# A change to a kernel

A Trainium2 kernel in raw Bass. Each change is traced through the code before it is run; then its result is given, and at the end why.

## The inputs

From the reference program:

~~~python
kernel_name = 'mk_xattn_ffn_d1_seqx_r4_72a2ea'
~~~

The reference program's inputs, by name, type and shape:

~~~text
x: float32 [32, 128, 256]
ctx_1024: float32 [32, 128, 256]
L0_xattn_igate_kernel: float32 [768, 4]
L0_xattn_igate_bias: float32 [4]
L0_xattn_fgate_kernel: float32 [768, 4]
L0_xattn_fgate_bias: float32 [4]
L0_xattn_outnorm_scale: float32 [256]
L0_ffn_router_w: float32 [8, 256]
L0_ffn_w1: float32 [8, 256, 1024]
L0_ffn_w2: float32 [8, 1024, 256]
~~~

## The kernel

This version passes the check below. Parts that the changes do not touch are left out, as marked.

~~~python
from contextlib import ExitStack
import numpy as np
import concourse.bass as bass
from concourse import mybir
ALU = mybir.AluOpType
ACT = mybir.ActivationFunctionType
AX = mybir.AxisListType
F32, F16, BF16, I32 = mybir.dt.float32, mybir.dt.float16, mybir.dt.bfloat16, mybir.dt.int32
P = 128
NB, S, D = 32, 128, 256
NH, DH = 4, 64
NE, HID = 8, 1024
G = 4
NG = NB // G
NT = NB * S
CK = D // P
MK = HID // P
R = G * NH
GC = 2 * NH
ROW = D + 4
REGION = NT + P
RING = 3
VW = DH + 2
# ... lines 24 to 29 left out
W1, W2 = CK * HID, MK * D
EPS = 1e-5
NEG = -1e30
SPLIT = {-1: (0,), 0: (1, 2), 1: (3,), 2: (4,), 3: (5,), 4: (6,), 5: (7,)}
LATE = (-2, -1, 1)
BEATS = {7: 8, 8: 8, 9: 8}
# ... lines 36 to 50 left out
C_F32 = C_RB + NH
B_IDENT = 0
B_MASK = B_IDENT + P
B_TRI = B_MASK + NH * P
# ... lines 55 to 57 left out
def after(eng, sem, value):
    if isinstance(value, int) and value <= 0:
        return
    eng.wait_ge(sem, value)
def apart(eng, sem):
    eng.sem_inc(sem, 1)
def build(nc, x, ctx_t, gate_w_in, gate_b_in, gamma, rw_t, w1, w2, cf, cb, pad_rows, out):
    with ExitStack() as stack:
# ... lines 66 to 84 left out
        gam = sb("gam", [P, D])
        rw_all = sb("rw_all", [P, CK * NE + WIDE])
        rwT = rw_all[:, 0:CK * NE].rearrange("p (j n) -> p j n", j=CK)
        mhalf = sb("mhalf", [P, R])
        xa = sb("xa", [P, NB, D])
        kT = [sb(f"kT{p}", [P, G, CK, P]) for p in range(3)]
        vt_all = [sb(f"vt{p}", [P, R * VW + WIDE - VW]) for p in range(2)]
        vt = [v[:, 0:R * VW].rearrange("p (b h d) -> p b h d", b=G, h=NH) for v in vt_all]
# ... lines 93 to 97 left out
        xn = sb("xn", [P, G, D])
        qT = [sb(f"qT{p}", [P, G, CK, P]) for p in range(2)]
        gsb = sb("gsb", [P, G, GC])
        ga = sb("ga", [P, G, NH])
        ge = sb("ge", [P, G, NH])
        gl_ = sb("gl_", [P, G, NH])
        lf = sb("lf", [P, G, NH])
        csb = sb("csb", [P, G, NH])
# ... lines 106 to 108 left out
        rM = sb("rM", [P, NH, P])
        mm_ = sb("mm", [P, G, NH])
        en = [sb(f"en{p}", [P, R]) for p in range(2)]
        dt_ = [sb(f"dt{i}", [P, 2, 512]) for i in range(2)]
        ct = [sb(f"ct{i}", [P, 2, 512]) for i in range(2)]
        u = sb("u", [P, R, VW])
        sq = sb("sq", [P, R, DH])
        ss = sb("ss", [P, R])
        n0 = sb("n0", [P, R])
        n1 = sb("n1", [P, R])
        n2 = sb("n2", [P, R])
        hv = sb("hv", [P, R])
        hl = sb("hl", [P, R])
        hr0 = sb("hr0", [P, R])
        hra = sb("hra", [P, R])
        hrs = sb("hrs", [P, R])
        hn = sb("hn", [P, G, D])
# ... lines 126 to 172 left out
        xT = [free[:, D * i:D * (i + 1)].bitcast(F16).rearrange("p (j n) -> p j n", j=2 * CK) for i in range(RING)]
        yc = free[:, D * RING:D * (RING + 1)]
        gf = [free[:, 4 * D + 512 * a:4 * D + 512 * (a + 1)] for a in range(2)]
        gh, gl = ([[free[:, 8 * D + (4 * i + 2 * q + a) * D:8 * D + (4 * i + 2 * q + a + 1) * D].bitcast(F16)
# ... lines 177 to 179 left out
        yc = free[:, D * RING:D * (RING + 1)]
        yo = [sb(f"yo{i}", [P, D])[:, :] for i in range(OUT)]
        dst = [sb(f"dst{i}", [P, 1], I32) for i in range(OUT)]
        bank = [ps(f"bank{i}", [P, 512]) for i in range(8)]
# ... lines 184 to 189 left out
        VO = 512 - (NH - 1) * VW - WIDE
        CS = SB[:, 0:R]
# ... lines 192 to 201 left out
        s_gws = sem("gate_weights_summed")
        s_prep = sem("prepared_by_vector")
        s_prepg = sem("prepared_by_pool")
        s_x = [sem(f"x_loaded{g}") for g in range(NG)]
# ... lines 206 to 221 left out
        s_lf = sem("gate_log_forget")
        s_csp = sem("gate_cumsum")
        s_csb = sem("gate_cumsum_copied")
# ... lines 225 to 238 left out
        s_u = sem("pv_copied")
        s_sq = sem("pv_squared")
        s_ss = sem("pv_sumsq")
        s_n = sem("normaliser_steps")
# ... lines 243 to 246 left out
        s_hn = sem("head_scaled")
        s_tg = sem("head_gamma")
        s_x1 = sem("x1_ready")
        s_x1o = [sem(f"x1_stored{g}") for g in range(NG)]
# ... lines 251 to 265 left out
        s_rank = sem("ranks_ready")
        s_sa = sem("slots_picked")
# ... lines 268 to 302 left out
        NN = 4
        def groups(step):
            def group(g):
                return g if 0 <= g < NG else None
            for t in range(-2, NG + 2):
# ... lines 308 to 328 left out
        def _(sp):
# ... lines 330 to 346 left out
            def store_x1(g):
                sp.wait_ge(s_x1, g + 1)
# ... lines 349 to 357 left out
            sp.dma_start(gam[:, :], gamma.rearrange("(o d) -> o d", o=1).to_broadcast([P, D])).then_inc(s_sml, 16)
# ... lines 359 to 402 left out
            def step(T, k, n, t, m, l):
                if k is not None and k > 1:
                    if T < min(STAGES):
                        load_k(k)
                    if k + 1 < NG and T < min(STAGES) - 1:
                        load_x(k + 1)
                    if T == min(STAGES) - 1:
                        for g in range(k + 1, NG):
# ... lines 411 to 423 left out
        def _(pe):
            pe.wait_ge(s_cst, 16)
            pe.wait_ge(s_gws, 1)
# ... lines 427 to 436 left out
                for b2 in range(2):
                    for j in range(CK):
                        mm = pe.transpose(o[:, (2 * b2 + j) * P:(2 * b2 + j + 1) * P],
                                          xn[:, 2 * h + b2, j * P:(j + 1) * P], ident)
                mm.then_inc(s_tq, 1)
            def gates(g):
                pe.wait_ge(s_k[g % 3], 16 * (g // 3 + 1))
                after(pe, s_lgc, g - 2)
                after(pe, s_sa, g - 3)
                for b in range(G):
                    pe.wait_ge(s_qk, 2 * g + b // 2 + 1)
                    for j in range(2 * CK):
                        left = qT[g % 2][:, b, j, :] if j < CK else kT[g % 3][:, b, j - CK, :]
                        mm = pe.matmul(SB[:, SFO + b * GC:SFO + b * GC + WIDE], left,
                                       gate_all[:, j * GC:j * GC + WIDE],
                                       start=(j == 0), stop=(j == 2 * CK - 1), skip_group_check=True)
                mm.then_inc(s_gt, 1)
            def centre(g):
                for h in range(2):
                    o = turn_bank(t_bank(g - 1, h), (s_vc, 2 * g + h + 1))
                    for b2 in range(2):
                        for j in range(CK):
                            mm = pe.matmul(o[:, (2 * b2 + j) * P:(2 * b2 + j + 1) * P], kT[g % 3][:, 2 * h + b2, j, :],
                                           cst[:, C_CEN:C_CEN + P], start=True, stop=True)
                    mm.then_inc(s_cen, 1)
            def cumsum(g):
                pe.wait_ge(s_lf, g + 1)
                if g - 1 >= min(BEATS):
                    pe.wait_ge(s_u, 4 * (g - 1) + 1)
                    pe.wait_ge(s_sq, 4 * (g - 1) + 1)
                pe.matmul(CS, tri, lf[:, :, :], start=True, stop=True).then_inc(s_csp, 1)
            def decay_turn(g):
                pe.wait_ge(s_ax, g + 1)
                o = turn_bank(TB, (s_scan, g + 1), (s_lA, g + 1))
                pe.transpose(o[:, 0:P], at[:, :, :].rearrange("p b j -> p (b j)"), ident).then_inc(s_lt, 1)
            def max_turn(g):
                pe.wait_ge(s_scan, g + 1)
                o = turn_bank(t_bank(g - 1, 1), (s_mm, g + 1))
                pe.transpose(o[:, 0:P], ms[:, :], ident).then_inc(s_mt, 1)
            def logd(g, h):
                after(pe, s_dt, 4 * g + 2 * h)
                if h == 0:
                    after(pe, s_gf, 2 * first_beat(g))
                    after(pe, s_gh, 2 * first_beat(g))
                    pe.wait_ge(s_lA, g + 1)
                    pe.wait_ge(s_rM, g + 1)
                for b2 in range(2):
                    pe.matmul(DB[b2][:, :], cbf[:, B_IDENT:B_IDENT + P], cbf[:, B_MASK:B_MASK + NH * P],
                              start=True, stop=False)
                for b2 in range(2):
                    r0 = 32 * (2 * h + b2)
                    pe.matmul(DB[b2][:, :], lA[r0:r0 + 32, :], rM[r0:r0 + 32, :, :],
                              start=False, stop=True).then_inc(s_d, 1)
            def scores(g, h):
                if h == 0:
                    after(pe, s_u, 4 * g)
# ... lines 493 to 495 left out
                for b2 in range(2):
                    b = 2 * h + b2
                    for hp in range(2):
                        for par in range(2):
                            rows_ = slice(DH * par, DH * par + DH)
# ... lines 501 to 504 left out
            def values(g, b):
                pe.wait_ge(s_ct, 4 * g + 2 * (b // 2) + 2)
                if b == 0:
                    pe.wait_ge(s_vc, 2 * g + 2)
                    if g < min(BEATS):
                        after(pe, s_u, 4 * g - 2)
                        after(pe, s_sq, 4 * g - 2)
                    else:
                        pe.wait_ge(s_gb, min(g + 2, NG))
                        after(pe, s_lgc, g - 1)
                if b == 1:
                    if g >= min(BEATS):
                        pe.wait_ge(s_csb, min(g + 2, NG))
                    pe.wait_ge(s_u, 4 * g + 1)
                    pe.wait_ge(s_sq, 4 * g + 1)
                o = v_bank(g, b)[:, VO if b < 2 and g >= min(BEATS) else 0:]
                for h4 in range(NH):
                    c0 = (2 * (b % 2) + h4 // 2) * P
                    v0 = (NH * b + h4) * VW
                    mm = pe.matmul(o[:, h4 * VW:h4 * VW + WIDE], ct[b // 2][:, h4 % 2, c0:c0 + P],
                                   vt_all[g % 2][:, v0:v0 + WIDE], start=True, stop=True, skip_group_check=True)
                mm.then_inc(s_pv, 1)
            def router_turn(g, h):
                pe.wait_ge(s_xn2, 2 * g + h + 1)
                o = turn_bank(t_bank(g + 1, h), (s_rTc, 2 * g + h + 1))
                for b2 in range(2):
                    for j in range(CK):
                        mm = pe.transpose(o[:, (2 * b2 + j) * P:(2 * b2 + j + 1) * P],
                                          rowb[g % 2][:, 2 * h + b2, j * P:(j + 1) * P], ident)
                mm.then_inc(s_rt, 1)
            def logits(g):
                if g == 0:
                    pe.wait_ge(s_sml, N_SML)
                after(pe, s_sa, g)
                pe.wait_ge(s_csb, min(g + 3, NG))
                if g + 1 >= min(BEATS):
                    pe.wait_ge(s_u, 4 * min(g + 1, NG - 1) + 2)
                    pe.wait_ge(s_sq, 4 * min(g + 1, NG - 1) + 2)
                after(pe, s_nc, sum(T < g + 2 for T in STAGES))
                for b in range(G):
                    pe.wait_ge(s_rTc, 2 * g + b // 2 + 1)
                    for j in range(CK):
                        mm = pe.matmul(SB[:, LGO + b * NE:LGO + b * NE + WIDE], rT[:, b, j, :],
                                       rw_all[:, j * NE:j * NE + WIDE],
                                       start=(j == 0), stop=(j == CK - 1), skip_group_check=True)
# ... lines 550 to 556 stand in the diff
                    pe.wait_ge(s_sq, 4 * (g + 2) + 2)
                q = msk[g % 2]
                pe.matmul(RK, tri_h, q[:, 1:G + 1, :], start=True, stop=False, skip_group_check=True)
                for n in range(G):
                    mm = pe.matmul(RK[:, n * NE:], ones_h, q[:, 0:G - n, :], start=False,
                                   stop=(n == G - 1), skip_group_check=True)
                mm.then_inc(s_rank, 1)
            def counts(g):
                pe.wait_ge(s_cum, g + 1)
                pe.wait_ge(s_sa, g + 1)
                pe.matmul(CN, ones_h, msk[(g + 1) % 2][:, 0, :], start=True, stop=True).then_inc(s_cnt, 1)
            def tile_turn(i, k, it):
                pe.wait_ge(s_xr[k], 16 * (it + 1))
                if isinstance(i, int):
                    o = turn_bank(TB, (s_xtc, i + 1))
                else:
                    pe.wait_ge(s_xtc, i)
                    o = TB
                for j in range(CK):
                    mm = pe.transpose(o[:, j * P:(j + 1) * P], xrow[k][:, j * P:(j + 1) * P], ident)
                mm.then_inc(s_xtp, 1)
            def hidden(i, k, it, a):
                if a == 0:
                    pe.wait_ge(s_wr1[k], 16 * PIECES * (it + 1))
                    pe.wait_ge(s_xtc, i + 1)
                    if isinstance(i, int):
                        for T in BEATS:
                            if i == first_beat(T):
                                pe.wait_ge(s_dt, 4 * min(T + 1, NG))
                after(pe, s_gf, 2 * i + a - 1)
                after(pe, s_gh, 2 * i + a - 1)
                for m4 in range(4):
                    m = 4 * a + m4
                    o = HB[a][:, m4 * P:(m4 + 1) * P]
                    for c in range(CK):
                        hi = wring[:, k, c * HID + m * P:c * HID + (m + 1) * P]
                        lo = wring[:, k, W1 + c * HID + m * P:W1 + c * HID + (m + 1) * P]
                        pe.matmul(o, hi, xT[k][:, c, :], start=(c == 0), stop=False)
# ... lines 595 to 597 left out
            def output(i, k, o, it, a):
# ... lines 599 to 602 left out
                if a == 0:
                    after(pe, s_yo, i - 1)
                    if isinstance(i, int) and i < 2:
                        pe.wait_ge(s_u, 4 * min(BEATS) - 2)
                        pe.wait_ge(s_sq, 4 * min(BEATS) - 2)
                        pe.wait_ge(s_rTc, 2 * (min(BEATS) - 1))
                        pe.wait_ge(s_mm, min(min(BEATS) + 1, NG))
                Y = YB[o % 2]
                for m4 in range(4):
                    w = 2 * W1 + (4 * a + m4) * 2 * D
                    pe.matmul(Y[:, 0:2 * D], gh[o % 2][a][:, m4, :], wring[:, k, w:w + 2 * D],
                              start=(a == 0 and m4 == 0), stop=False, skip_group_check=True)
                    mm = pe.matmul(Y[:, D:2 * D], gl[o % 2][a][:, m4, :], wring[:, k, w:w + D],
# ... lines 616 to 629 left out
            def step(T, k, n, t, m, l):
                if t is not None:
                    if t == 0:
                        pe.wait_ge(s_cbf, 16)
                    logd(t, 0)
                if n is not None:
                    turn(n, 0)
                if l is not None:
                    logits(l)
                if t is not None:
                    scores(t, 0)
                if n is not None:
                    turn(n, 1)
                if t is not None:
                    logd(t, 1)
                if n is not None:
                    gates(n)
                if t is not None:
                    scores(t, 1)
                if n is not None and T in BEATS:
                    centre(n)
                if T == min(BEATS):
                    for b in range(G):
                        values(t, b)
                    tile_turn(0, 0, 0)
                quarters(T, part, 0, 1)
# ... lines 656 to 661 stand in the diff
                    cumsum(n)
                quarters(T, part, 3, 5)
                if t is not None and T not in BEATS:
                    values(t, 1)
                quarters(T, part, 5, 6)
# ... lines 667 to 673 stand in the diff
                    values(t, 2)
                if n is not None:
                    max_turn(n)
                if T in STAGES:
                    counts(l)
                quarters(T, part, 10, 14)
                if t is not None and T not in BEATS:
                    values(t, 3)
                quarters(T, part, 14, 19)
                if m is not None:
                    router_turn(m, 0)
                quarters(T, part, 19, 23)
                if m is not None:
                    router_turn(m, 1)
                quarters(T, part, 23, 32)
            groups(step)
            rest(pe, part)
            last = (TILES - 1, (TILES - 1) % RING, (TILES - 1) % OUT, (TILES - 1) // RING)
            output(*last, 0)
            output(*last, 1)
        @block.scalar
        def _(act):
            act.preload_act_table_set("natural_log_exp_and_others")
            def x_norm(g):
                act.wait_ge(s_nm1, g + 1)
# ... lines 699 to 703 left out
            def x1_norm(g, h):
# ... lines 705 to 707 left out
                for b in (2 * h, 2 * h + 1):
                    ins = act.activation(rowb[g % 2][:, b, 0:D], xa[:, G * g + b, :], ACT.Identity,
# ... lines 710 to 717 left out
            def log_sigmoid(g):
                act.wait_ge(s_gb, g + 1)
                act.activation(ga[:, :, :], gsb[:, :, NH:2 * NH], ACT.Abs).then_inc(s_ga, 1)
                act.wait_ge(s_ga, g + 1)
                act.activation(ge[:, :, :], ga[:, :, :], ACT.Exp, scale=-1.0).then_inc(s_ge, 1)
                act.wait_ge(s_ge, g + 1)
                after(act, s_lf, g)
                act.activation(gl_[:, :, :], ge[:, :, :], ACT.Ln, bias=1.0).then_inc(s_gl, 1)
            def rows_left(g):
                if g == 0:
                    act.wait_ge(s_cst, 16)
                act.wait_ge(s_scan, g + 1)
                after(act, s_d, 4 * g)
                act.activation(lA[:, :], TB[:, 0:P], ACT.Identity, bias=cst[:, C_LB:C_LB + 1],
                               scale=cst[:, C_LA:C_LA + 1]).then_inc(s_lA, 1)
            def floor(g):
                act.wait_ge(s_mm, g + 1)
                after(act, s_n, NN * (g - 1))
                act.activation(en[g % 2][:, :], mm_[:, :, :].rearrange("p b h -> p (b h)"), ACT.Exp, scale=-1.0
                               ).then_inc(s_en, 1)
            def decay(g, b):
                act.wait_ge(s_d, 4 * g + b + 1)
                after(act, s_ct, 4 * (g - 1) + 2 * (b // 2) + 2)
                act.activation(dt_[b // 2][:, :, (b % 2) * 2 * P:(b % 2 + 1) * 2 * P],
# ... lines 742 to 749 stand in the diff
                act.activation(u[:, NH * b:NH * (b + 1), :], hd, ACT.Copy).then_inc(s_u, 1)
                act.activation(sq[:, NH * b:NH * (b + 1), :], hd[:, :, 0:DH], ACT.Square,
                               scale=(DH * EPS) ** -0.5).then_inc(s_sq, 1)
            def head_root(g):
                act.wait_ge(s_n, NN * (g + 1))
                act.activation(hl[:, :], hv[:, :], ACT.Ln).then_inc(s_hl, 1)
                act.wait_ge(s_hl, g + 1)
                after(act, s_hrs, g)
                act.activation(hr0[:, :], hl[:, :], ACT.Exp, scale=-0.5).then_inc(s_hr0, 1)
            def centred(g, h):
                act.wait_ge(s_cen, 2 * g + h + 1)
                after(act, s_pv, 4 * (g - 1))
                act.activation(vt[g % 2][:, 2 * h:2 * h + 2, :, 0:DH],
                               t_bank(g - 1, h)[:, :].rearrange("p (b h d) -> p b h d", b=2, h=NH), ACT.Copy
                               ).then_inc(s_vc, 1)
            def weights_high(e):
                p = e % 2
                act.wait_ge(s_wst[p], 32 * (e // 2 + 1))
                after(act, s_wo[p], 16 * (e // 2))
                act.activation(wcv[p][:, 0:W1], wst[p][:, 0:W1], ACT.Copy, scale=WSCALE).then_inc(s_wh1, 1)
                act.activation(wcv[p][:, 2 * W1:].rearrange("p (m k n) -> p m k n", m=MK, k=2)[:, :, 0, :],
                               wst[p][:, W1:W1 + W2].rearrange("p (m n) -> p m n", m=MK), ACT.Copy, scale=WSCALE
                               ).then_inc(s_wh2, 1)
            def router_turned(g, h):
# ... lines 774 to 785 left out
            def store_x1(g):
                act.wait_ge(s_x1, g + 1)
# ... lines 788 to 802 left out
            def cross(i, o):
# ... lines 804 to 806 left out
                act.activation(yc, YB[o % 2][:, D:2 * D], ACT.Copy, scale=cw[o][:, :]).then_inc(s_yc, 1)
# ... lines 808 to 898 left out
        def _(dve):
            w8 = cst[:, C_W8:C_W8 + NE].unsqueeze(1).to_broadcast([P, G, NE])
            def spread(t):
                return t.unsqueeze(2).to_broadcast([P, G, NE])
# ... lines 903 to 910 left out
                    dve.bn_aggr(mv1[:, b, :], st1[:, b, :]).then_inc(s_mv1, 1)
            def x_shift(g):
                dve.wait_ge(s_rs1, g + 1)
                after(dve, s_xn, g)
                dve.scalar_tensor_tensor(nm1[:, :], mv1[:, :, 0], -1.0, rs1[:, :], ALU.mult, ALU.mult
                                         ).then_inc(s_nm1, 1)
            def x1_stats(g, b):
                dve.wait_ge(s_x1, g + 1)
                dve.bn_stats(st2[:, b, :], xa[:, G * g + b, :]).then_inc(s_bn2, 1)
            def x1_moments(g, b):
                if b == 0:
                    after(dve, s_ve2, g)
                dve.wait_ge(s_bn2, G * g + b + 1)
                dve.bn_aggr(mv2[:, b, :], st2[:, b, :]).then_inc(s_mv2, 1)
            def x1_shift(g):
                dve.wait_ge(s_rs2, g + 1)
                after(dve, s_xn2, 2 * g)
                dve.scalar_tensor_tensor(nm2[:, :], mv2[:, :, 0], -1.0, rs2[:, :], ALU.mult, ALU.mult
                                         ).then_inc(s_nm2, 1)
            def head_newton(g):
                dve.wait_ge(s_hr0, g + 1)
                dve.scalar_tensor_tensor(hra[:, :], hv[:, :], -0.5, hr0[:, :], ALU.mult, ALU.mult).then_inc(s_hra, 1)
                dve.wait_ge(s_hra, 2 * g + 1)
                dve.tensor_tensor(hl[:, :], hra[:, :], hr0[:, :], ALU.mult).then_inc(s_hra, 1)
                dve.wait_ge(s_hra, 2 * g + 2)
# ... lines 936 to 949 stand in the diff
                dve.wait_ge(s_kq, 2 * g + h + 1)
                dve.wait_ge(s_dt, 4 * g + 2 * h + 2)
                after(dve, s_pv, 4 * (g - 1) + 2 * h + 2)
                dve.scalar_tensor_tensor(ct[h][:, par, :], KB[par][:, :], DH ** -0.5, dt_[h][:, par, :],
                                         ALU.mult, ALU.mult).then_inc(s_ct, 1)
            def weights_low(e, half):
                p = e % 2
                if half == 1:
                    return weights_low_2(e, p)
                dve.wait_ge(s_wh1, e + 1)
                dve.scalar_tensor_tensor(wcv[p][:, W1:2 * W1], wst[p][:, 0:W1], WSCALE, wcv[p][:, 0:W1],
                                         ALU.mult, ALU.subtract).then_inc(s_wl1, 1)
            def weights_low_2(e, p):
                dve.wait_ge(s_wh2, e + 1)
                v = wcv[p][:, 2 * W1:].rearrange("p (m k n) -> p m k n", m=MK, k=2)
                dve.scalar_tensor_tensor(v[:, :, 1, :], wst[p][:, W1:W1 + W2].rearrange("p (m n) -> p m n", m=MK),
                                         WSCALE, v[:, :, 0, :], ALU.mult, ALU.subtract).then_inc(s_wl2, 1)
            def gates_biased(g):
                dve.wait_ge(s_gt, g + 1)
                after(dve, s_ga, g)
                dve.tensor_tensor(gsb[:, :, :], SF.rearrange("p (b j) -> p b j", b=G), gate_b[:, :, :], ALU.add
                                  ).then_inc(s_gb, 1)
            def log_forget(g):
                dve.wait_ge(s_gb, g + 1)
                dve.wait_ge(s_gl, g + 1)
                after(dve, s_csp, g)
                dve.scalar_tensor_tensor(lf[:, :, :], gsb[:, :, NH:2 * NH], 0.0, gl_[:, :, :], ALU.min, ALU.subtract
                                         ).then_inc(s_lf, 1)
            def decay_in(g):
# ... lines 979 to 981 left out
                dve.tensor_tensor(at[:, :, 0:2 * NH].rearrange("p b (k h) -> p b k h", k=2),
                                  gsb[:, :, 0:NH].unsqueeze(2).to_broadcast([P, G, 2, NH]),
                                  cs.unsqueeze(2).to_broadcast([P, G, 2, NH]), ALU.subtract).then_inc(s_ax, 1)
            def cumsum_copy(g):
                dve.wait_ge(s_csp, g + 1)
                dve.tensor_copy(csb[:, :, :], CS.rearrange("p (b h) -> p b h", b=G)).then_inc(s_csb, 1)
            def cummax(g):
                dve.wait_ge(s_lt, g + 1)
                after(dve, s_mt, g)
                dve.tensor_tensor_scan(ms[:, :], TB[:, 0:P], cst[:, C_MM:C_MM + 1].to_broadcast([P, P]), -3e38,
                                       ALU.max, ALU.mult).then_inc(s_scan, 1)
            def rows_right(g):
                dve.wait_ge(s_scan, g + 1)
                after(dve, s_d, 4 * g)
                dve.scalar_tensor_tensor(rM[:, :, :], ms[:, :].unsqueeze(1).to_broadcast([P, NH, P]),
                                         cst[:, C_RA:C_RA + 1],
                                         cst[:, C_RB:C_RB + NH].unsqueeze(2).to_broadcast([P, NH, P]),
                                         ALU.add, ALU.mult).then_inc(s_rM, 1)
            def max_token(g):
                dve.wait_ge(s_mt, g + 1)
                dve.wait_ge(s_csb, g + 1)
                after(dve, s_en, g)
                dve.tensor_tensor(mm_[:, :, :], t_bank(g - 1, 1)[:, 0:P].rearrange("p (b j) -> p b j", b=G)[:, :, NH:2 * NH],
                                  csb[:, :, :], ALU.add).then_inc(s_mm, 1)
            def router(g, j):
# ... lines 1007 to 1016 left out
                elif j == 3:
                    dve.wait_ge(s_r, r + 2)
                    dve.tensor_tensor(key[:, :, :], eq[:, :, :], w8, ALU.mult).then_inc(s_r, 1)
                elif j == 4:
                    dve.wait_ge(s_r, r + 3)
                    dve.wait_ge(s_sc[g % 2], 16 * (2 * G * (g // 2) + 1))
                    dve.reduce_max(rowb[g % 2][:, :, D + 3], key[:, :, :], AX.X).then_inc(s_r, 1)
                elif j == 5:
                    dve.wait_ge(s_r, r + 4)
                    dve.tensor_tensor(oh[:, 0, :, :], w8, spread(rowb[g % 2][:, :, D + 3]), ALU.is_equal).then_inc(s_r, 1)
                elif j == 6:
                    dve.wait_ge(s_r, r + 5)
                    dve.scalar_tensor_tensor(lg2[:, :, :], oh[:, 0, :, :], -3e38, lg[:, :, :], ALU.mult, ALU.add
# ... lines 1030 to 1038 left out
                elif j == 9:
                    dve.wait_ge(s_r, r + 8)
                    dve.tensor_tensor(key[:, :, :], eq[:, :, :], w8, ALU.mult).then_inc(s_r, 1)
# ... lines 1042 to 1057 left out
            def slots(g):
                dve.wait_ge(s_rank, g + 1)
                dve.tensor_tensor(sa[:, :, :, :].rearrange("p k b e -> p k (b e)"),
                                  oh[:, :, :, :].rearrange("p k b e -> p k (b e)"),
                                  RK.unsqueeze(1).to_broadcast([P, 2, G * NE]), ALU.mult).then_inc(s_sa, 1)
            def meta(g, j):
                if j == 0:
                    dve.wait_ge(s_e21, g + 1)
                    dve.tensor_scalar(den[:, :], e21[:, :], 1.0, WSCALE, ALU.add, ALU.mult).then_inc(s_me, 1)
                elif j == 1:
                    dve.wait_ge(s_sa, g + 1)
# ... lines 1069 to 1071 left out
                elif j == 2:
                    dve.wait_ge(s_me, NM * g + 2)
                    dve.reciprocal(c1[:, :], den[:, :]).then_inc(s_me, 1)
                    dve.tensor_copy(rowb[g % 2][:, :, D].bitcast(I32), cst[:, C_TOK + G * g:C_TOK + G * (g + 1)])
                elif j == 3:
                    dve.wait_ge(s_me, NM * g + 3)
                    dve.tensor_tensor(rowb[g % 2][:, :, D + 2], e21[:, :], c1[:, :], ALU.mult).then_inc(s_me, 1)
                elif j == 4:
                    dve.wait_ge(s_me, NM * g + 4)
                    dve.tensor_tensor(rowb[g % 2][:, :, D + 1], c1[:, :], rowb[g % 2][:, :, D + 2], ALU.subtract
                                      ).then_inc(s_meta, 1)
            def head_var(g, j):
                if j == 0:
                    dve.wait_ge(s_u, G * (g + 1))
                    dve.wait_ge(s_en, g + 1)
                    dve.scalar_tensor_tensor(n0[:, :], u[:, :, DH], -1.0, en[g % 2][:, :], ALU.mult, ALU.max
                                             ).then_inc(s_n, 1)
# ... lines 1089 to 1091 left out
                elif j == 2:
                    dve.wait_ge(s_n, NN * g + 1)
                    dve.tensor_tensor(n1[:, :], n0[:, :], u[:, :, DH], ALU.max).then_inc(s_n, 1)
                elif j == 3:
                    dve.wait_ge(s_n, NN * g + 2)
                    dve.scalar_tensor_tensor(n2[:, :], n1[:, :], 2e-6, n1[:, :], ALU.add, ALU.mult).then_inc(s_n, 1)
                elif j == 4:
                    dve.wait_ge(s_ss, g + 1)
                    dve.wait_ge(s_n, NN * g + 3)
                    after(dve, s_hrs, g)
                    dve.scalar_tensor_tensor(hv[:, :], ss[:, :], 1e-12, n2[:, :], ALU.add, ALU.add).then_inc(s_n, 1)
# ... lines 1103 to 1110 left out
            def list_counts(T):
# ... lines 1112 to 1118 left out
                link(dve.tensor_tensor(te3[:, :, :], ncnt[:, :].unsqueeze(2).to_broadcast([P, NE, NB]),
                                       cst[:, thr:thr + NB].unsqueeze(1).to_broadcast([P, NE, NB]),
# ... lines 1121 to 1124 left out
                link(dve.scalar_tensor_tensor(wt[:, :], av[:, :], -1.0, dd33[:, :], ALU.mult, ALU.add))
            def list_experts(T):
                j0, j1, n, last, q_b = listed(T)
                link(dve.tensor_tensor(le[:, 0:n, :], q_b.unsqueeze(2).to_broadcast([P, n, NE]),
                                       ctl[:, :].unsqueeze(1).to_broadcast([P, n, NE]), ALU.is_ge))
                link(dve.reduce_sum(idr[:, j0:j1], le[:, 0:n, :], AX.X))
                link(dve.tensor_tensor(lw[:, 0:n, :], le[:, 0:n, :], wt[:, :].unsqueeze(1).to_broadcast([P, n, NE]),
                                       ALU.mult))
                link(dve.reduce_sum(adr[:, j0:j1], lw[:, 0:n, :], AX.X))
            def list_rows(T):
# ... lines 1135 to 1137 left out
                link(dve.tensor_scalar(adr[:, j0:j1], ad2[:, j0:j1], float(SPARE // P), float(P), ALU.min, ALU.mult))
                link(dve.tensor_scalar(ekey[:, j0:j1], etab[:, j0:j1], -1.0, float(NE), ALU.mult, ALU.add))
# ... lines 1140 to 1152 left out
            def copies(i, k, o):
# ... lines 1154 to 1163 left out
                dve.tensor_scalar(cw0[:, :], xrow[k][:, D + 3:D + 4], key_i,
                                  xrow[k][:, D + 1:D + 2], ALU.is_equal, ALU.mult).then_inc(s_cw0, 1)
                dve.wait_ge(s_cw0, i + 1)
                after(dve, s_oa, 16 * (i - OUT + 1))
                dve.tensor_copy(dst[o][:, :], xrow[k][:, D:D + 1].bitcast(I32))
                dve.tensor_tensor(cw[o][:, :], cw0[:, :], xrow[k][:, D + 2:D + 3], ALU.add).then_inc(s_cw, 1)
# ... lines 1170 to 1175 left out
            def sum_up(i, o):
                dve.wait_ge(s_yc, i + 1)
                after(dve, s_oa, 16 * (i - OUT + 1))
                dve.scalar_tensor_tensor(yo[o], YB[o % 2][:, 0:D], cw[o][:, 0:1], yc, ALU.mult, ALU.add
# ... lines 1180 to 1197 left out
            dve.tensor_tensor(gate_w[:, CK:2 * CK, :], gate_w[:, CK:2 * CK, :], gate_w[:, 2 * CK:3 * CK, :], ALU.add
                              ).then_inc(s_gws, 1)
            x_moments(0)
            x_shift(0)
            x_stats(1)
            dve.wait_ge(s_cst, 16)
            dve.wait_ge(s_sml, N_SML)
            dve.wait_ge(s_cbf, 16)
            dve.tensor_copy(msk[0][:, 0, :], base_h).then_inc(s_gws, 1)
            dve.tensor_scalar(gam[:, :], gam[:, :], EPS ** -0.5, None, ALU.mult).then_inc(s_gws, 1)
            dve.wait_ge(s_gws, 3)
            def step(T, k, n, t, m, l):
                def if_k(f, *a):
                    if k is not None and k > 0:
                        f(k, *a)
                def if_n(f, *a):
                    if n is not None:
                        f(n, *a)
                def if_t(f, *a):
                    if t is not None:
                        f(t, *a)
                def if_m(f, *a):
                    if m is not None:
                        f(m, *a)
                def if_l(f, *a):
                    if l is not None:
                        f(l, *a)
# ... lines 1225 to 1231 stand in the diff
                    if_m(residual)
                    if_l(router, 3)
                    if_l(router, 4)
                    if_t(scores, 0, 1)
                    if_l(router, 5)
                    if_m(x1_stats, 0)
                    if_l(router, 6)
                    if_m(x1_stats, 1)
                    if_l(router, 7)
                    if_m(x1_stats, 2)
                    if_l(router, 8)
                    if_m(x1_stats, 3)
                    if_l(router, 9)
                    if_m(x1_moments, 0)
                    if_n(gates_biased)
                    if_l(router, 10)
                    if_m(x1_moments, 1)
                    if_m(x1_moments, 2)
                    if_l(router, 11)
                    if_m(x1_moments, 3)
                    if_l(router, 12)
                    if_t(scores, 1, 0)
                    if_l(router, 13)
                    if_t(scores, 1, 1)
                    if T == min(BEATS):
                        copies(0, 0, 0)
                        for j in (0, 2, 3, 1, 4):
                            if_t(head_var, j)
                    quarters(T, part, 0, 2)
                else:
                    for j in range(14):
                        if_l(router, j)
# ... lines 1264 to 1270 stand in the diff
                        if_m(x1_stats, b)
                    for b in range(G):
# ... lines 1273 to 1278 stand in the diff
                if_n(cumsum_copy)
# ... lines 1280 to 1300 stand in the diff
                if T in STAGES:
                    list_counts(T)
                quarters(T, part, 14, 16)
                if T in STAGES:
                    list_experts(T)
                quarters(T, part, 16, 18)
                for e in low_now:
                    weights_low(e, 1)
                if T not in BEATS:
                    for j in (0, 2, 3, 1, 4):
                        if_t(head_var, j)
                quarters(T, part, 18, 20)
                if T + 3 < NG:
                    x_stats(T + 3)
                if t is not None and T not in BEATS:
                    head_newton(t)
                if T in STAGES:
                    list_rows(T)
                quarters(T, part, 20, 32)
                for e in SPLIT.get(T, ())[len(low_now):]:
                    weights_low(e, 0)
                    weights_low(e, 1)
            groups(step)
            rest(dve, part)
            sum_up(TILES - 1, (TILES - 1) % OUT)
        @block.gpsimd
        def _(pool):
            for p in range(2):
                pool.memset(vt[p][:, :, :, DH:VW], 1.0).then_inc(s_prepg, 1)
                pool.memset(vt_all[p][:, R * VW:], 0.0).then_inc(s_prepg, 1)
            pool.memset(mhalf[:, :], -0.5).then_inc(s_prepg, 2)
            pool.wait_ge(s_prepg, 6)
            def x_rstd(g):
                pool.wait_ge(s_mv1, G * (g + 1))
                pool.tensor_scalar(ve1[:, :], mv1[:, :, 1], EPS, None, ALU.add).then_inc(s_ve1, 1)
                pool.wait_ge(s_ve1, g + 1)
                after(pool, s_xn, g)
                after(pool, s_nm1, g)
                pool.tensor_tensor(rs1[:, :], ve1[:, :], mhalf[:, 0:G], ALU.pow).then_inc(s_rs1, 1)
            def x1_rstd(g):
                pool.wait_ge(s_mv2, G * (g + 1))
                pool.tensor_scalar(ve2[:, :], mv2[:, :, 1], EPS, None, ALU.add).then_inc(s_ve2, 1)
                pool.wait_ge(s_ve2, g + 1)
                after(pool, s_xn2, 2 * g)
                pool.tensor_tensor(rs2[:, :], ve2[:, :], mhalf[:, 0:G], ALU.pow).then_inc(s_rs2, 1)
            def head_rstd(g):
# ... lines 1347 to 1352 stand in the diff
                    pool.wait_ge(s_meta, g + 1)
                    pool.wait_ge(s_slot, g + 1)
                for k in range(2):
                    pool.indirect_dma_start(
                        out=rows[:, :], out_offset=bass.IndirectOffsetOnAxis(ap=slot[g % 2][:, k, b:b + 1], axis=0),
                        in_=rowb[g % 2][:, b, :], in_offset=None).then_inc(s_sc[g % 2], 16)
            x_rstd(0)
            def pad_spare():
                pool.wait_ge(s_prep, 16)
                pool.dma_start(rows[SPARE:SPARE + P, :], pad[:, :]).then_inc(s_sc[0], 16)
                pool.dma_start(out[NT:NT + P, :], pad[:, 0:D]).then_inc(s_sc[1], 16)
            stored = [0]
            def add(i, o):
                if isinstance(i, int):
                    for T, (j0, j1) in STAGES.items():
                        if j0 <= i:
                            while stored[0] <= T - 2:
                                pool.wait_ge(s_x1o[stored[0]], 16)
                                stored[0] += 1
                    if i == 0:
                        pool.wait_ge(s_sc[1], 16)
                pool.wait_ge(s_yo, i + 1)
                pool.wait_ge(s_cw, i + 1)
                if not (isinstance(i, int) and i == 0):
                    pool.wait_ge(s_oa, 16 * i)
                    apart(pool, s_apart["pool"])
                pool.indirect_dma_start(
                    out=out[:, :], out_offset=bass.IndirectOffsetOnAxis(ap=dst[o][:, 0:1], axis=0),
                    in_=yo[o], in_offset=None, compute_op=ALU.add).then_inc(s_oa, 16)
            def part(s, i, k, o, it):
                if s == 3 and not (isinstance(i, int) and i == 0):
                    add(i - 1, (o - 1) % OUT)
            def step(T, k, n, t, m, l):
                if l is not None and 0 < l and T not in BEATS:
                    pool.wait_ge(s_kq, 2 * t + 1)
                    scatter(l - 1, 3)
                if m is not None and T <= min(BEATS):
                    x1_rstd(m)
                quarters(T, part, 0, 5)
                if m is not None and T > min(BEATS):
                    x1_rstd(m)
                if k is not None and k > 0:
# ... lines 1395 to 1403 stand in the diff
                    pool.wait_ge(s_pv, 4 * t + 4)
                    pool.wait_ge(s_n, NN * (t + 1))
                    scatter(l, 2)
                    if T + 1 in BEATS:
                        scatter(l, 3)
                quarters(T, part, 9, 12)
                if l is not None and T in BEATS:
                    scatter(l, 1)
                quarters(T, part, 12, 15)
                if l is not None and T in BEATS:
                    scatter(l, 2)
                quarters(T, part, 15, 18)
                if l is not None and T in BEATS:
                    scatter(l, 3)
                quarters(T, part, 18, 32)
                if T == 0:
                    pad_spare()
            groups(step)
            while stored[0] < NG:
                pool.wait_ge(s_x1o[stored[0]], 16)
                stored[0] += 1
            rest(pool, part)
            add(TILES - 1, (TILES - 1) % OUT)
            pool.wait_ge(s_oa, 16 * TILES)
def constants():
# ... lines 1429 to 1432 left out
    cf[:, C_CEN:C_CEN + P] = np.eye(P) - (part[:, None] // DH == part[None] // DH) / DH
# ... lines 1434 to 1445 left out
    cf[:, C_LA] = row < NH
    cf[:, C_LB] = (row >= NH) & (row < 2 * NH)
    cf[:, C_MM] = (row >= NH) & (row < 2 * NH)
    cf[:, C_RA] = row < NH
    for h in range(NH):
        col = C_RB + 2 * (h % 2) + h // 2
        cf[row == h, col] = 1.0
        cf[row == NH + h, col] = -1.0
    cb = np.zeros((P, C_BF), np.float32)
    cb[:, B_IDENT:B_IDENT + P] = np.eye(P)
    cb[:, B_MASK:B_MASK + NH * P] = np.tile(np.where(part[None] < part[:, None], NEG, 0.0), (1, NH))
# ... lines 1457 to 1463 left out
    pad[:, D] = (NT + part).astype(np.int32).view(np.float32)
    return cf, cb, pad
def laid_out(inputs):
# ... lines 1467 to 1470 left out
    gw[:, :, 0:2 * NH] = gates.reshape(3 * CK, P, 2 * NH)
    gb = np.zeros((P, G, GC), np.float32)
    gb[:, :, 0:NH] = a["L0_xattn_igate_bias"]
    gb[:, :, NH:2 * NH] = a["L0_xattn_fgate_bias"]
# ... lines 1475 to 1486 left out
def kernel(**inputs):
# ... lines 1488 to 1495 left out
    out = nc.dram_tensor("out", (NT + P, D), F32, kind="ExternalOutput").ap()
    build(nc, *args, out)
    r = run_bass_kernel_spmd(nc, [arrays], core_ids=[0])
    return r.results[0]["out"][:NT].reshape(NB, S, D)
~~~

## The check

Each version is built for the chip and then run in the instruction-level simulator with its race detector on. The run must end, and the outputs must be finite and agree with the reference within bounds. A version can fail by a data race, a semaphore race, a deadlock, NaN or inf, wrong values, a read of memory that it has not written, or a refusal by the build. The simulator fills memory that was never written with NaN and refuses most reads of bytes that still belong to an earlier tile.

## Change 1, to the kernel above

~~~diff
--- before.py
+++ after.py
@@ -550,7 +550,7 @@
                 mm.then_inc(s_lg, 1)
             def ranks(g):
                 pe.wait_ge(s_msk, g + 1)
-                after(pe, s_csb, min(g + 4, NG))
+                after(pe, s_csb, min(g + 4, NG) if g + 2 in BEATS or g + 2 >= NG else g + 3)
                 pe.wait_ge(s_lgc, g + 1)
                 if min(BEATS) <= g + 2 < NG:
                     pe.wait_ge(s_u, 4 * (g + 2) + 2)
@@ -656,6 +656,8 @@
                 if t is not None and T not in BEATS:
                     values(t, 0)
                 quarters(T, part, 1, 3)
+                if l is not None and T < min(BEATS):
+                    ranks(l)
                 if n is not None and T not in BEATS:
                     centre(n)
                 if n is not None:
@@ -667,7 +669,7 @@
                 if n is not None:
                     decay_turn(n)
                 quarters(T, part, 6, 8)
-                if l is not None:
+                if l is not None and T >= min(BEATS):
                     ranks(l)
                 quarters(T, part, 8, 10)
                 if t is not None and T not in BEATS:
@@ -742,8 +744,9 @@
                                DB[b % 2][:, :].rearrange("p (a n) -> p a n", a=2), ACT.Exp).then_inc(s_dt, 1)
             def values(g, b):
                 act.wait_ge(s_pv, 4 * g + b + 1)
+                after(act, s_tg, G * (g - 1) + b + 1)
                 if b == 0:
-                    after(act, s_hn, g)
+                    after(act, s_n, NN * g)
                     after(act, s_ss, g)
                 v0 = VO if b < 2 and g >= min(BEATS) else 0
                 hd = v_bank(g, b)[:, v0:v0 + NH * VW].rearrange("p (h d) -> p h d", h=NH)
@@ -936,14 +939,12 @@
                 dve.scalar_tensor_tensor(hrs[:, :], hl[:, :], 1.5, hr0[:, :], ALU.add, ALU.mult).then_inc(s_hrs, 1)
             def head_norm(g):
                 dve.wait_ge(s_hrs, g + 1)
-                dve.tensor_tensor(hn[:, :, :].rearrange("p b (h d) -> p (b h) d", h=NH), u[:, :, 0:DH],
-                                  hrs[:, :].unsqueeze(2).to_broadcast([P, R, DH]), ALU.mult).then_inc(s_hn, 1)
-            def head_gamma(g):
+                dve.wait_ge(s_tg, G * (g + 1))
+                heads = hn[:, :, :].rearrange("p b (h d) -> p (b h) d", h=NH)
+                dve.tensor_tensor(heads, heads, hrs[:, :].unsqueeze(2).to_broadcast([P, R, DH]), ALU.mult
+                                  ).then_inc(s_hn, 1)
+            def residual(g):
                 dve.wait_ge(s_hn, g + 1)
-                dve.tensor_tensor(hn[:, :, :], hn[:, :, :], gam[:, :].unsqueeze(1).to_broadcast([P, G, D]),
-                                  ALU.mult).then_inc(s_tg, 1)
-            def residual(g):
-                dve.wait_ge(s_tg, g + 1)
                 xg = xa[:, G * g:G * (g + 1), :]
                 dve.tensor_tensor(xg, xg, hn[:, :, :], ALU.add).then_inc(s_x1, 1)
             def scores(g, h, par):
@@ -1225,7 +1226,6 @@
                 if T <= min(BEATS):
                     if_m(head_norm)
                     if_l(router, 0)
-                    if_m(head_gamma)
                     if_l(router, 1)
                     if_t(scores, 0, 0)
                     if_l(router, 2)
@@ -1264,7 +1264,6 @@
                     quarters(T, part, 0, 2)
                     if_m(head_norm)
                     quarters(T, part, 2, 3)
-                    if_m(head_gamma)
                     quarters(T, part, 3, 4)
                     if_m(residual)
                     for b in range(G):
@@ -1273,6 +1272,13 @@
                         if_m(x1_moments, b)
                     quarters(T, part, 4, 5)
                 if_n(log_forget)
+                if T < min(BEATS):
+                    if_l(meta, 0)
+                    if_l(slots)
+                    if_l(meta, 2)
+                    if_l(meta, 1)
+                    if_l(meta, 3)
+                    if_l(meta, 4)
                 if T <= min(BEATS):
                     quarters(T, part, 2, 5)
                 if_n(decay_in)
@@ -1280,21 +1286,26 @@
                 low_now = SPLIT.get(T, ())[:1] if T not in LATE else ()
                 for e in low_now:
                     weights_low(e, 0)
-                if_l(meta, 0)
+                if T >= min(BEATS):
+                    if_l(meta, 0)
                 if_k(x_moments)
                 quarters(T, part, 5, 7)
                 if_m(x1_shift)
                 quarters(T, part, 7, 8)
                 if_n(cummax)
                 quarters(T, part, 8, 9)
-                if_l(slots)
-                if_l(meta, 2)
+                if T >= min(BEATS):
+                    if_l(slots)
+                    if_l(meta, 2)
                 quarters(T, part, 9, 11)
-                if_l(meta, 1)
+                if T >= min(BEATS):
+                    if_l(meta, 1)
                 if_n(rows_right)
-                if_l(meta, 3)
+                if T >= min(BEATS):
+                    if_l(meta, 3)
                 if_k(x_shift)
-                if_l(meta, 4)
+                if T >= min(BEATS):
+                    if_l(meta, 4)
                 quarters(T, part, 11, 13)
                 if_n(max_token)
                 quarters(T, part, 13, 14)
@@ -1347,6 +1358,15 @@
                 pool.wait_ge(s_n, NN * (g + 1))
                 after(pool, s_hn, g)
                 pool.tensor_tensor(hrs[:, :], hv[:, :], mhalf[:, :], ALU.pow).then_inc(s_hrs, 1)
+            def head_gamma(g, b):
+                if g == 0 and b == 0:
+                    pool.wait_ge(s_gws, 3)
+                pool.wait_ge(s_u, G * g + b + 1)
+                if b == 0:
+                    after(pool, s_x1, g)
+                pool.tensor_tensor(hn[:, b, :].rearrange("p (h d) -> p h d", h=NH),
+                                   u[:, NH * b:NH * (b + 1), 0:DH],
+                                   gam[:, :].rearrange("p (h d) -> p h d", h=NH), ALU.mult).then_inc(s_tg, 1)
             def scatter(g, b):
                 if b == 0:
                     pool.wait_ge(s_xn2, 2 * (g + 1))
@@ -1395,9 +1415,19 @@
                     x_rstd(k)
                 if t is not None and T in BEATS:
                     head_rstd(t)
+                if t is not None:
+                    head_gamma(t, 0)
+                    if T in BEATS:
+                        head_gamma(t, 1)
+                        head_gamma(t, 2)
+                        head_gamma(t, 3)
                 quarters(T, part, 5, 9)
                 if l is not None:
                     scatter(l, 0)
+                if t is not None and T not in BEATS:
+                    head_gamma(t, 1)
+                    head_gamma(t, 2)
+                    head_gamma(t, 3)
                 if l is not None and T not in BEATS:
                     pool.wait_ge(s_pv, 4 * t + 3)
                     scatter(l, 1)
~~~

### Trace

1. Hunks in order.
   - PE `ranks(g)`: the `s_csb` threshold becomes `g + 3`, except where `g + 2` is in BEATS or at least NG.
   - PE step: for `T < 7`, `ranks(l)` moves ahead of `centre(n)` and `cumsum(n)`. The old place stays for `T >= 7`.
   - ACT `values`: gains a wait on `s_tg`, and `s_hn >= g` becomes `s_n >= NN*g`. Buffer `u`.
   - DVE `head_norm`: in place on `hn`, after `s_tg`. DVE `head_gamma` and its two calls go, and `residual` waits `s_hn` only.
   - DVE step: for `T < 7`, `meta` and `slots` move to just after `log_forget(n)`. Buffers RK, `sa`, `rowb`.
   - Pool: new `head_gamma(g, b)` reads `u` and `gam`, writes `hn`, counts `s_tg` by 4 per group. Calls are added to the Pool step.

2. Step indices. The body of `groups` is left out. `ranks(l)` had `g + 4` on `s_csb`, and it followed `cumsum(n)` and the BEATS test `g + 2`. `logits` uses `g + 3`. These fit k=T+2, n=T+1, t=T, m=T-1, l=T-2. At T=2: n=3, t=2, m=1, l=0. At T=6: n=7, t=6, m=5, l=4.

3. The `s_csb` threshold. At T=2, `ranks(0)` waits 3, so copies of groups 0, 1, 2 are done; group 2 was n at T=1. The old value 4 would need `cumsum(3)`, which is now behind `ranks` on PE, and would deadlock. At T=6, l=4, it waits 7: groups 0 to 6, the last being n at T=5. At T=7, `g + 2 = 7` is in BEATS, so it waits min(9, 8) = 8, with `ranks` in its old place. The threshold is right.

4. Can `ranks(l)` hit `gates_biased(n)`, which reads SF in SB after `s_gt`? `ranks` waits `s_msk >= g + 1`. On DVE `gates_biased` stands between router 9 and router 10. The line that increments `s_msk` is left out, but the mask of two picks needs the second pick, whose key is formed in router 9. The increment thus comes from router 10 or later, behind `gates_biased` in a strict FIFO queue. This closes as far as the printed order allows.

5. What stands behind the moved `ranks` on PE? For T=2: `ranks(0)`, `centre(3)`, `cumsum(3)`. Does anything between `s_rank` and `cumsum`'s matmul wait for the reader of RK? The reader is `slots(0)`: `dve.wait_ge(s_rank, g + 1)`, then a `tensor_tensor` over `RK`, incrementing `s_sa`. `cumsum(3)` is printed whole: `pe.wait_ge(s_lf, g + 1)`, the `s_u`/`s_sq` pair only when `g - 1 >= 7`, then `pe.matmul(CS, ...)`. `s_lf` comes from `log_forget(3)`, which stands before `slots(0)` on DVE. It shows nothing about `slots`. `centre` waits through `turn_bank` on counts of the t banks, fed by ACT, not `s_sa`.

6. Are RK and CS in one bank? `CS = SB[:, 0:R]`. The definition of RK is left out. The waits speak for SB: `gates`, writing `SB[:, SFO...]`, has `after(pe, s_sa, g - 3)`; `logits`, writing `SB[:, LGO...]`, has `after(pe, s_sa, g)`; neither reads or writes `sa`. `ranks` itself waited for `s_csb` and `s_lgc`, which are reads of CS and the logits. Such waits have a purpose if RK shares their bank. In the old order `cumsum(n)` came before `ranks(l)`, and the next step's first SB write, `logits(l+1)`, waited for `s_sa >= l+1`. So `cumsum` needed no `s_sa` wait then; now it does.

7. The PSUM page of the Trainium skill states that a TensorE write and a VectorE read in one bank and quadrant at once is a `PSUM_COLLISION`, at disjoint columns too. CS and RK both span all 128 partitions. In T=2..6, n=3..7, the pair `slots(l)` reading RK and `cumsum(n)` writing CS has no order. `meta(l, 0)` may hold DVE on `s_e21` before `slots` while PE finishes `centre` and passes `s_lf`. Correct columns do not help. This is a finding.

8. Pool `head_gamma` and `u`. Pool reads `u` block b after `s_u >= 4g + b + 1`. ACT overwrites it in `values(g+1, b)` after `s_tg >= 4g + b + 1`: for g=0, b=3 the threshold is 4, and the fourth increment is `head_gamma(0, 3)`. ACT threshold at g=0 is at most 0 and skipped. Column DH is read by `head_var` j=0 and 2; `s_n >= 4g` covers the whole previous group. `sq` still has `s_ss`. Ordered.

9. `hn`. Pool's first block waits `s_x1 >= g`, so `residual(g-1)` has read all of it; later blocks follow in Pool's program behind that satisfied wait. `head_norm(g)` waits `s_tg >= 4(g+1)`, then `residual` waits `s_hn`. In-place multiplication at equal offsets is sound. `gam` is loaded under `s_sml`, scaled by DVE at `s_gws` 3, and Pool waits for 3. Shapes are [128, 4, 64] for all three operands, all SBUF, so Pool is legal. The product order differs only by rounding.

10. Deadlock through `s_tg`? ACT `values(3, 0)` at T=3 waits 9, from Pool at T=2, `head_gamma(2, 0)`. That needs `s_u >= 9` and `s_x1 >= 2`, which is `residual(1)` early in DVE's T=2. Blocks 1 to 3 follow `scatter(0, 0)`, which needs meta and slots of T=2. At T=7 all four blocks precede `quarters(5, 9)`, and `head_norm(7)` at T=8 waits 32. No cycle shows.

11. Early `meta`/`slots`: PE reaches `ranks(l)` without `decay_in` or `cumsum_copy`, so `slots` before them does not close a cycle. Where ACT issues e21 is left out. `meta` 2 to 4 write `rowb` columns after router 4's `s_sc` wait. These close as far as the printed lines go; ACT's order is left out.

12. Weighing: the `u`/`hn` handover is counted properly. The moved `ranks` leaves `cumsum(n)` unordered against `slots(l)` in the SB bank, first at T=2. That RK lies in SB is inferred from the `s_sa` waits. The forecast is a PSUM bank conflict reported as a data race, with the residual doubt on RK's unseen definition.

Verdict before the run: it fails with a data race (chance of passing: 24 in 100).

### Result

The version failed with a data race.

~~~text
PsumBankConflict: PSUM bank conflict (core 0): PE WRITE(bank7) and the earlier DVE READ(bank7) both use PSUM bank 7, partitions 0-31, and nothing orders them: the earlier instruction is DVE instruction #150 and engine PE is only synchronized with DVE instructions through #148.
Prior Instruction I-11559 : DVE TensorTensor wait:S[ranks_ready]>=1 out=[dt.float32@sa_set:[[64, 128], [1, 64]]] in=[dt.float32@oh_set:[[64, 128], [1, 64]], dt.float32@bank7_set+16:[[512, 128], [0, 2], [1, 32]]] op=AluOpType.mult  update:S[slots_picked]++1
Current Instruction I-6200 :  PE Matmult wait:S[gate_log_forget]>=4 out=[dt.float32@bank7_set:[[512, 128], [1, 16]]] in=[dt.float32@lf_set:[[16, 128], [1, 16]], dt.float32@cst_set+128:[[544, 128], [1, 128]]] start_tensor_calc=True stop_tensor_calc=True tile_size=(128, 128) tile_position=(0, 0)  update:S[gate_cumsum]++1
~~~

## Trying a fix

Step 7 found it. `gate_log_forget` >= 4 marks PE's `cumsum(3)` at T=2; DVE #150, waiting `ranks_ready` >= 1, is `slots(0)` reading bank7+16. PE knows DVE only through #148. `cumsum(g)` must wait for `s_sa` >= g - 2, keeping `ranks` early.

~~~diff
--- before.py
+++ after.py
@@ -462,4 +462,5 @@
             def cumsum(g):
                 pe.wait_ge(s_lf, g + 1)
+                after(pe, s_sa, g - 2)
                 if g - 1 >= min(BEATS):
                     pe.wait_ge(s_u, 4 * (g - 1) + 1)
~~~

For n=3 to 7 the counts 1 to 5 cover `slots(0)` to `slots(4)`; earlier groups skip the wait. `ranks(l)` precedes `cumsum(n)` on PE, and `slots(l)` precedes `decay_in(n)` and `cumsum_copy(n)` on DVE, so no printed circle forms. Any ACT work that needs this cumsum already stands behind `slots` through DVE. The unseen ACT order before `s_e21` and a later fault in the moved `rowb` or `hn` work remain the risks. Chance of passing: 85 in 100.

The patched version passed the check.

The pass bears out that the wait in `cumsum` orders the reported pair; the patched version was not run on a chip. It cures the fault with no order beyond the missing one, and keeps `ranks`, `meta` and `slots` early. It gives up the overlap of `cumsum(n)` with `slots(l)`. Putting `slots(l)` ahead of `log_forget(n)` on DVE for `T < 7` would also order them, through `s_lf`; that placement was not run.

## Why change 1 failed

By the PSUM page of the Trainium skill and the message, a PE write and a VectorE read in one bank and quadrant at once collide, at disjoint columns too; a chip would be harmed when the two overlap. Before the change, `cumsum(n)` stood before `ranks(l)` in its step, and the next step's `logits(l+1)`, ahead of the next `cumsum`, waited for `slots(l)`.

The trace in hindsight. Steps 5 to 7 decided it and hold: the missing `s_sa` wait in `cumsum`, the bank inferred from the `s_sa` waits elsewhere, and the first pair at T=2. The result settles the doubt on RK, which starts at column 16 of bank 7, beside CS. Step 4 rested on the unprinted increment of `s_msk`, step 5 on the body of `turn_bank`, step 2 on the body of `groups` and step 11 on ACT's unprinted order; of these the message supports the pairing of n=3 with l=0 from step 2, and step 5's finding that nothing on PE before `cumsum(3)` waits for `slots(0)`, since it has PE synchronized with DVE only through #148. The patched version passed, so the check found no second fault behind the first.

To carry over. When a matmul group is moved ahead of another PE write to the same PSUM bank and quadrant, check that the other engine's read of the moved result and the later write are ordered, by a direct wait or through other waits, even at disjoint columns.
